# A change to a kernel

A Trainium2 kernel in raw Bass. Each change is traced through the code before it is run; then its result is given, and at the end why.

## The inputs

From the reference program:

~~~python
kernel_name = 'mk_xattn_ffn_d1_seqx_r4_925c16'
~~~

The reference program's inputs, by name, type and shape:

~~~text
x: float32 [32, 128, 1024]
ctx_1024: float32 [32, 128, 256]
L0_xattn_Wq: float32 [128, 128]
L0_xattn_Wk: float32 [128, 128]
L0_xattn_Wv: float32 [128, 128]
L0_xattn_Wskip: float32 [128, 128]
L0_ffn_qweight: int32 [512, 1024]
L0_ffn_scales: float32 [1024, 1]
L0_ffn_zeros: float32 [1024, 1]
L0_ffn_bias: float32 [1024]
~~~

## The kernel

This version passes the check below. Parts that the changes do not touch are left out, as marked.

~~~python
import numpy as np
import concourse.bass as bass
from concourse import mybir
from contextlib import ExitStack
F32 = mybir.dt.float32
F32R = mybir.dt.float32r
F16 = mybir.dt.float16
I32 = mybir.dt.int32
ALU = mybir.AluOpType
ACT = mybir.ActivationFunctionType
AX = mybir.AxisListType
def xattn_ffn_program(nc, x, ctx_in, wq, wk, wv, wskip, qweight, scales, zeros, bias, out):
    B, C, N = x.shape
    M = ctx_in.shape[2]
    OUT = qweight.shape[1]
    P = nc.NUM_PARTITIONS
    HALF = 512
    HALVES = N // HALF
    NT = N // P
    MT = M // P
    CHUNKS = 4
    TPC = NT // CHUNKS
    KT = N // P
    QT = qweight.shape[0] // P
    ZT = OUT // P
    EPS = 1e-5
    XN_SCALE = 1024.0
    P_SCALE = 2.0 ** 14
    V_TOP = 2.0 ** 15
    TINY = 1e-10
    SM_SCALE = 1.0 / float(np.sqrt(np.float32(C)))
    ZP_TERM, BIAS_IN, SEEDS = 8, 10, 11
    ROUND = float(2 ** 23)
    es = ExitStack()
    with es:
        def sb(name, shape, dt=F32):
            return es.enter_context(nc.sbuf_tensor("sb_" + name, shape, dt))
        def pb(name, shape, dt=F32):
            return es.enter_context(nc.psum_tensor("ps_" + name, shape, dt))
        def sem(name):
            return es.enter_context(nc.semaphore("s_" + name))
# ... lines 42 to 44 left out
        KEY, VAL, SKIP = range(3)
        proj = sb("proj", [C, 3, C])
# ... lines 47 to 51 left out
        nib_sb = sb("nib", [P, 2, OUT], I32)
        wf = sb("wf", [P, KT, OUT], F16)
        scale_row = sb("scale_row", [P, OUT])
        zp_sb = sb("zp", [P, 15, ZT])
        zp_small = sb("zp_small", [P, ZT], mybir.dt.uint32)
        seed_src = sb("seed_src", [P, ZT, 4, 32])
        seed_row = sb("seed_row", [P, OUT], F32R)
        seed_l = sb("seed_l", [P, 2, P], F32R)
        rs3 = sb("rs3", [P, 2, 2], F32R)
        x_sb = sb("x", [P, 4, N])
        ctx_sb = sb("ctx", [P, 2, M])
# ... lines 63 to 67 left out
        k_hi, k_lo = (sb(n, [P, 2, M], F32R) for n in ("k_hi", "k_lo"))
# ... lines 69 to 87 left out
        ps_o = [pb(f"o{k}", [P, HALF]) for k in range(HALVES)]
        ps_kv = pb("kv", [P, 2 * M])
        ps_y = [pb(f"y{k}", [P, HALF]) for k in range(HALVES)]
        ps_m = pb("m", [P, HALF])
        x_loaded, ctx_loaded, stored = sems("x_loaded", 4), sems("ctx_loaded", 2), sems("stored", 2)
        wkq_loaded, wvs_loaded = sem("wkq_loaded"), sem("wvs_loaded")
        q_loaded, row_loaded, zs_loaded = sems("q_loaded", QT), sem("row_loaded"), sem("zs_loaded")
        ident_made, ident_zero = sem("ident_made"), sem("ident_zero")
        w_step, w_scaled, proj_done, proj_kept = sem("w_step"), sem("w_scaled"), sem("proj_done"), sem("proj_kept")
        key_done, key_kept, k0_done, xchi0_done, xclo0_done = (sem(n) for n in ("key", "key_kept", "k0", "xchi0", "xclo0"))
        khi_done, klo_done = sem("khi"), sem("klo")
        nib_done, wf_done, zp_step = sem("nib_done"), sem("wf_done"), sem("zp_step")
        src_done, rows_turned, rows_done, seed_made = sem("src"), sem("rows_turned"), sem("rows"), sem("seed_made")
        st1_done, mv1_done, ve1_done, rstd1_done = (sem(n) for n in ("st1", "mv1", "ve1", "rstd1"))
        xc_done, xchi_done, xclo_done = (sem(n) for n in ("xc", "xchi", "xclo"))
        amax_done, kv_done, t_step, kvhi_done, kvlo_done = (sem(n) for n in ("amax", "kv", "t_step", "kvhi", "kvlo"))
        scores_done, max_done, exp_done = sems("scores", CHUNKS), sems("max", CHUNKS), sems("exp", CHUNKS)
# ... lines 105 to 112 left out
        def ran(b, back=0):
            return 0 <= b - back < B
        def nth(k, slots, per=16):
            return (k // slots + 1) * per
        def run_steps(step):
            for t in range(-2, B + 3):
                step(t)
        block = es.enter_context(nc.Block())
        @block.sync
        def _(sp):
# ... lines 123 to 179 left out
                    turn_probs(b, 1)
                if ran(a):
                    turn_xn(a)
            run_steps(step)
            for par in range(2):
                sp.wait_ge(stored[par], 32 * (B // 2))
        @block.gpsimd
        def _(pool):
# ... lines 188 to 192 left out
                               base=0, pattern=[[-1, P]], channel_multiplier=1).then_inc(ident_made, 1)
            pool.wait_ge(ident_made, 2)
            pool.memset(seed_l[:, :, :].bitcast(F32), 0.0).then_inc(seed_made, 1)
            pool.wait_ge(seed_made, 1)
            for k in (2, 3):
                pool.memset(seed_l[32 * k:32 * k + 1, :, :].bitcast(F32), 1.0).then_inc(seed_made, 1)
            pool.wait_ge(seed_made, 3)
            def write_out(c, h):
# ... lines 201 to 206 left out
            def normalise(b, j):
                pool.wait_ge(rsum_done[j], b + 1)
                for t in range(TPC):
                    last = pool.tensor_scalar(prob[:, j, t, :], prob[:, j, t, :], rsum[:, j, t:t + 1], P_SCALE,
                                              ALU.mult, ALU.mult)
                last.then_inc(norm_done[j], 1)
            def inverse_std1(m):
                pool.wait_ge(ve1_done, m + 1)
                if ran(m, 2):
                    pool.wait_ge(kvlo_done, m - 1)
                pool.tensor_tensor(rstd1[:, m % 2:m % 2 + 1], ve1[:, :], neg_half[:, :],
                                   ALU.pow).then_inc(rstd1_done, 1)
            def centred_lo(n, h):
                if h == 0:
                    pool.wait_ge(xchi_done, n)
                cols = slice(h * HALF, (h + 1) * HALF)
                last = pool.tensor_tensor(xc_lo[:, n % 3, cols], xc[:, cols], xc_hi[:, n % 3, cols].bitcast(F32),
                                          ALU.subtract)
                if h == HALVES - 1:
                    last.then_inc(xclo_done, 1)
            def inverse_std2(a):
                pool.wait_ge(ve2_done, a + 1)
                if ran(a, 1):
                    pool.wait_ge(xn_done, a)
                pool.tensor_tensor(rstd2[:, :], ve2[:, :], neg_half[:, :], ALU.pow).then_inc(rstd2_done, 1)
                pool.wait_ge(rstd2_done, a + 1)
                pool.tensor_scalar(nb2[:, :], mv2[:, 0:1], rstd2[:, :], -1.0, ALU.mult,
                                   ALU.mult).then_inc(nb2_done, 1)
            def split_row_sum(a):
                par = a % 2
                pool.wait_ge(xn_done, a + 1)
                if ran(a, 2):
                    pool.wait_ge(rs_loaded[par], nth(a - 2, 2, 48))
                pool.tensor_copy(rs3[:, par, 0:1], rs2[:, :]).then_inc(rshi_done, 1)
                pool.wait_ge(rshi_done, a + 1)
                pool.tensor_tensor(rs3[:, par, 1:2], rs2[:, :], rs3[:, par, 0:1].bitcast(F32),
                                   ALU.subtract).then_inc(rs3_done, 1)
            def xn_low(a):
                pool.wait_ge(xnhi_done, a + 1)
                for k in (0, KT // 2):
                    last = pool.tensor_tensor(xn_lo[:, k:k + KT // 2, :], xn[:, k:k + KT // 2, :],
                                              xn_hi[:, k:k + KT // 2, :], ALU.subtract)
                last.then_inc(xnlo_done, 1)
            def step(t):
                m, n, b, a, c = t + 2, t + 1, t, t - 1, t - 3
                if ran(c):
                    write_out(c, 0)
                    write_out(c, 1)
                if ran(b):
                    normalise(b, 0)
                if ran(m):
                    inverse_std1(m)
                if ran(n) and n > 0:
                    centred_lo(n, 0)
                if ran(b):
                    normalise(b, 1)
                    normalise(b, 2)
                if ran(n) and n > 0:
                    centred_lo(n, 1)
                if ran(a):
                    inverse_std2(a)
                if ran(b):
                    normalise(b, 3)
                if ran(a):
                    split_row_sum(a)
                    xn_low(a)
            run_steps(step)
        @block.scalar
        def _(act):
            for dst, src in ((wk_sb, wk), (wq_sb, wq)):
                act.dma_start(dst[:, :], src).then_inc(wkq_loaded, 16)
            for k, src in ((0, zeros), (1, scales), (BIAS_IN, bias)):
                act.dma_start(zp_sb[:, k, :], src.rearrange("a (p t) -> (a p) t", t=ZT)).then_inc(zs_loaded, 16)
            def keep_projections():
                act.wait_ge(proj_done, 2)
                for k in (VAL, SKIP):
                    act.activation(proj[:, k, :], ps_m[:, (k - VAL) * C:(k - VAL + 1) * C], ACT.Copy,
                                   scale=(1.0, -1.0)[k - VAL]).then_inc(proj_kept, 1)
            def centre(n):
                act.wait_ge(mv1_done, n + 1)
                if ran(n, 1):
                    act.wait_ge(xclo_done, n)
                act.activation(xc[:, :], x_sb[:, n % 4, :], ACT.Identity, bias=mv1[:, 0:1],
                               scale=-1.0).then_inc(xc_done, 1)
            def centred_hi(n):
                act.wait_ge(xc_done, n + 1)
                if ran(n, 3):
                    act.wait_ge(attn_done[1], n - 2)
                act.activation(xc_hi[:, n % 3, :], xc[:, :], ACT.Copy).then_inc(xchi_done, 1)
            def first_centred_hi(h):
                cols = slice(h * HALF, (h + 1) * HALF)
                act.wait_ge(xc_done, 1)
                act.activation(xc_hi[:, 0, cols], xc[:, cols], ACT.Copy).then_inc(xchi0_done, 1)
            def keys_hi(n):
                if n == 0:
                    act.wait_ge(k0_done, 1)
                    act.wait_ge(rstd1_done, 1)
                    act.activation(k_hi[:, 0, :], ps_o[1][:, 0:M], ACT.Copy,
                                   scale=rstd1[:, 0:1]).then_inc(khi_done, 1)
                    return
                act.wait_ge(kv_done, n + 1)
                act.wait_ge(rstd1_done, n + 1)
                if ran(n, 2):
                    act.wait_ge(scores_done[3], n - 1)
                act.activation(k_hi[:, n % 2, :], ps_kv[:, 0:M], ACT.Copy,
                               scale=rstd1[:, n % 2:n % 2 + 1]).then_inc(khi_done, 1)
            def values_hi(n):
                act.wait_ge(t_step, 4 * (n + 1))
                act.wait_ge(kv_done, n + 1)
                if ran(n, 3):
                    act.wait_ge(attn_done[1], n - 2)
                act.activation(wsk_hi[:, n % 3, :], proj[:, SKIP, :], ACT.Copy, scale=sk_scale[:, :])
                act.activation(v_hi[:, n % 3, :], ps_kv[:, M:2 * M], ACT.Copy,
                               scale=v_scale[:, :]).then_inc(kvhi_done, 1)
            def exps(b, j):
                act.wait_ge(max_done[j], b + 1)
                if ran(b, 1):
                    act.wait_ge(plo_done[j // 2], b)
                for t in range(TPC):
                    done = act.activation(prob[:, j, t, :], ps_e[j % 2][:, t, :], ACT.Exp,
                                          bias=neg_max[:, j, t:t + 1], accum_out=esum[:, j, t:t + 1])
                done.then_inc(exp_done[j], 1)
            def probs_hi(b, h):
                act.wait_ge(norm_done[2 * h], b + 1)
                act.wait_ge(norm_done[2 * h + 1], b + 1)
                if ran(b, 1):
                    act.wait_ge(pt_loaded[h], 32 * b)
                act.activation(p_hi[:, h, :, :].rearrange("n k (t m) -> n k t m", m=P),
                               prob[:, 2 * h:2 * h + 2, :, :].rearrange("n j t (k m) -> n k (j t) m", m=P),
                               ACT.Copy).then_inc(phi_done[h], 1)
            def apply_norm2(a):
                act.wait_ge(nb2_done, a + 1)
                if ran(a, 1):
                    act.wait_ge(xnlo_done, a)
                    act.wait_ge(rs3_done, a)
                act.activation(xn[:, :, :].rearrange("c (t e) r -> c t e r", e=2),
                               x1[:, a % 3, :].rearrange("c (t r e) -> c t e r", e=2, r=P),
                               ACT.Identity, bias=nb2[:, :], scale=rstd2[:, :],
                               accum_out=rs2[:, :]).then_inc(xn_done, 1)
            def xn_high(a):
                act.wait_ge(xn_done, a + 1)
                if ran(a, 1):
                    act.wait_ge(xnt_loaded[(a - 1) % 2], nth(a - 1, 2, 32))
                act.activation(xn_hi[:, :, :], xn[:, :, :], ACT.Copy).then_inc(xnhi_done, 1)
            def unpack(k):
                act.wait_ge(nib_done, k + 1)
                act.activation(wf[:, 2 * k, :], nib_sb[:, k % 2, :], ACT.Copy, scale=1.0 / XN_SCALE)
                act.activation(wf[:, 2 * k + 1, :], q_sb[:, k, :], ACT.Copy,
                               scale=1.0 / XN_SCALE).then_inc(wf_done, 1)
            def step(t):
                n, b, a = t + 1, t, t - 1
                if n == 0:
                    centre(0)
                    first_centred_hi(0)
                    keys_hi(0)
                    first_centred_hi(1)
                    keep_projections()
                    values_hi(0)
                elif ran(n):
                    centre(n)
                if ran(b):
                    exps(b, 0)
                if t == 2:
                    unpack(3)
                if ran(n) and n > 0:
                    keys_hi(n)
                    values_hi(n)
                    centred_hi(n)
                if ran(b):
                    exps(b, 1)
                if t in (0, 1):
                    unpack(2 * t)
                if ran(b):
                    exps(b, 2)
                    probs_hi(b, 0)
                    exps(b, 3)
                if ran(a):
                    apply_norm2(a)
                if ran(b):
                    probs_hi(b, 1)
                if ran(a):
                    xn_high(a)
                if t == 0:
                    unpack(1)
            run_steps(step)
        @block.vector
        def _(dve):
            def scale_weights():
                dve.wait_ge(wvs_loaded, 32)
                dve.tensor_reduce(wsum[:, :], wv_sb[:, :], AX.X, ALU.add,
# ... lines 397 to 405 left out
            def stats1(m, h):
                if h == 0:
                    dve.wait_ge(x_loaded[m % 4], nth(m, 4))
                last = dve.bn_stats(st1[:, h, :], x_sb[:, m % 4, h * HALF:(h + 1) * HALF])
                if h == HALVES - 1:
                    last.then_inc(st1_done, 1)
            def aggregate1(m):
                dve.wait_ge(st1_done, m + 1)
                if ran(m, 1):
                    dve.wait_ge(xc_done, m)
                dve.bn_aggr(mv1[:, :], st1[:, :, :]).then_inc(mv1_done, 1)
            def variance1(m):
                dve.wait_ge(mv1_done, m + 1)
                if ran(m, 1):
                    dve.wait_ge(rstd1_done, m)
                dve.tensor_scalar(ve1[:, :], mv1[:, 1:2], EPS, 1.0, ALU.add, ALU.mult).then_inc(ve1_done, 1)
            def context_max(m):
                dve.wait_ge(ctx_loaded[m % 2], nth(m, 2))
                if ran(m, 2):
                    dve.wait_ge(kv_done, m - 1)
                dve.tensor_reduce(amax[:, m % 2:m % 2 + 1], ctx_sb[:, m % 2, :], AX.X, ALU.max,
                                  apply_absolute_value=True).then_inc(amax_done, 1)
# ... lines 428 to 439 left out
            def keep_key():
                dve.wait_ge(key_done, 1)
                dve.tensor_scalar(proj[:, KEY, :], ps_o[0][:, 0:C], -SM_SCALE, None, ALU.mult).then_inc(key_kept, 1)
            def first_centred_lo(h):
                cols = slice(h * HALF, (h + 1) * HALF)
                dve.wait_ge(xchi0_done, h + 1)
                done = dve.tensor_tensor(xc_lo[:, 0, cols], xc[:, cols], xc_hi[:, 0, cols].bitcast(F32), ALU.subtract)
                done.then_inc((xclo0_done, xclo_done)[h], 1)
            def keys_lo(n):
                src = ps_kv if n else ps_o[1]
                dve.wait_ge(khi_done, n + 1)
                dve.scalar_tensor_tensor(k_lo[:, n % 2, :], src[:, 0:M], rstd1[:, n % 2:n % 2 + 1],
                                         k_hi[:, n % 2, :].bitcast(F32), ALU.mult, ALU.subtract).then_inc(klo_done, 1)
            def values_lo(n):
                dve.wait_ge(kvhi_done, n + 1)
                dve.scalar_tensor_tensor(wsk_lo[:, n % 3, :], proj[:, SKIP, :], sk_scale[:, :],
                                         wsk_hi[:, n % 3, :].bitcast(F32), ALU.mult, ALU.subtract)
                dve.scalar_tensor_tensor(v_lo[:, n % 3, :], ps_kv[:, M:2 * M], v_scale[:, :],
                                         v_hi[:, n % 3, :], ALU.mult, ALU.subtract).then_inc(kvlo_done, 1)
            def row_max(b, j):
                dve.wait_ge(scores_done[j], b + 1)
                dve.tensor_reduce(neg_max[:, j, :], ps_e[j % 2][:, :, :], AX.X, ALU.max,
                                  negate=True).then_inc(max_done[j], 1)
            def invert(b, j):
                dve.wait_ge(exp_done[j], b + 1)
                dve.reciprocal(rsum[:, j, :], esum[:, j, :]).then_inc(rsum_done[j], 1)
            def probs_lo(b, h):
                dve.wait_ge(phi_done[h], b + 1)
                dve.tensor_tensor(p_lo[:, h, :, :].rearrange("n k (t m) -> n k t m", m=P),
                                  prob[:, 2 * h:2 * h + 2, :, :].rearrange("n j t (k m) -> n k (j t) m", m=P),
                                  p_hi[:, h, :, :].rearrange("n k (t m) -> n k t m", m=P),
                                  ALU.subtract).then_inc(plo_done[h], 1)
            def residual(a, h):
                cols = slice(h * HALF, (h + 1) * HALF)
                dve.wait_ge(attn_done[h], a + 1)
                if ran(a, 3) and h == 0:
                    dve.wait_ge(out_done[1], a - 2)
                dve.scalar_tensor_tensor(x1[:, a % 3, cols], ps_o[h][:, :], o_scale[:, a % 3:a % 3 + 1],
                                         x_sb[:, a % 4, cols], ALU.mult, ALU.add).then_inc(x1_done[h], 1)
            def stats2(a, h):
                dve.wait_ge(x1_done[h], a + 1)
                last = dve.bn_stats(st2[:, h, :], x1[:, a % 3, h * HALF:(h + 1) * HALF])
                if h == HALVES - 1:
                    last.then_inc(st2_done, 1)
# ... lines 484 to 491 left out
            def scale_product(q, h):
                dve.wait_ge(y_done[h], q + 1)
                if ran(q, 1):
                    dve.wait_ge(out_done[h], q)
                elif h == 0:
                    dve.wait_ge(row_loaded, 16)
                dve.tensor_tensor(prod[:, h, :], ps_y[h][:, :], scale_row[:, h * HALF:(h + 1) * HALF],
                                  ALU.mult).then_inc(prod_done[h], 1)
            def nibbles(k):
                dve.wait_ge(q_loaded[k], 16)
                if k >= 2:
                    dve.wait_ge(wf_done, k - 1)
                dve.tensor_scalar(nib_sb[:, k % 2, :], q_sb[:, k, :], 15, None, ALU.bitwise_and)
                dve.tensor_scalar(q_sb[:, k, :], q_sb[:, k, :], 4, 15, ALU.logical_shift_right,
                                  ALU.bitwise_and).then_inc(nib_done, 1)
            zp_count = [0]
            def link(ins):
                zp_count[0] += 1
                ins.then_inc(zp_step, 1)
                dve.wait_ge(zp_step, zp_count[0])
            def cut(hi, lo, v):
                link(dve.tensor_scalar(hi.bitcast(I32), v.bitcast(I32), -4096, None, ALU.bitwise_and))
                link(dve.tensor_tensor(lo, v, hi, ALU.subtract))
            z, s, recip, quot, qh, ql, sh, sl, rem, tmp = (zp_sb[:, k, :] for k in range(10))
            def zero_point_quotient():
                dve.wait_ge(zs_loaded, 48)
                link(dve.reciprocal(recip, s))
                link(dve.tensor_tensor(quot, z, recip, ALU.mult))
                cut(qh, ql, quot)
                cut(sh, sl, s)
                for n, (u, v) in enumerate(((qh, sh), (qh, sl), (ql, sh), (ql, sl))):
                    link(dve.tensor_tensor(tmp, u, v, ALU.mult))
                    link(dve.tensor_tensor(rem, z if n == 0 else rem, tmp, ALU.subtract))
                link(dve.tensor_tensor(tmp, rem, recip, ALU.mult))
                link(dve.tensor_tensor(quot, quot, tmp, ALU.add))
            def zero_point_factor():
                link(dve.scalar_tensor_tensor(qh, quot, -1.0, quot, ALU.mult, ALU.max))
                link(dve.tensor_scalar(zp_small[:, :], qh, ROUND, None, ALU.is_lt))
                link(dve.tensor_scalar(qh, qh, ROUND, ROUND, ALU.add, ALU.subtract))
                link(dve.tensor_scalar(ql, quot, 0.0, 2.0, ALU.is_ge, ALU.mult))
                link(dve.tensor_scalar(ql, ql, 1.0, None, ALU.subtract))
                link(dve.tensor_tensor(qh, qh, ql, ALU.mult))
                link(dve.copy_predicated(quot, zp_small[:, :], qh))
                link(dve.tensor_scalar(zp_sb[:, ZP_TERM, :], quot, -1.0 / XN_SCALE, None, ALU.mult))
            def seed_sources():
                zs, bs, zh, zl, bh, bl = (zp_sb[:, k, :] for k in (ZP_TERM, BIAS_IN, SEEDS, SEEDS + 1, SEEDS + 2,
                                                                   SEEDS + 3))
                cut(zh, zl, zs)
                link(dve.tensor_tensor(bs, bs, recip, ALU.mult))
                cut(bh, bl, bs)
                for k in range(4):
                    last = dve.tensor_copy(seed_src[:, :, k, :],
                                           zp_sb[:, SEEDS + k, :].unsqueeze(2).broadcast_to((P, ZT, 32)))
                last.then_inc(src_done, 1)
            def seed_rows():
                dve.wait_ge(rows_turned, 2)
                row = seed_row[:, :].rearrange("m (p t) -> m t p", t=ZT)
                for h in range(HALVES):
                    dve.tensor_copy(row[:, 4 * h:4 * h + 4, :],
                                    ps_y[h][:, :].rearrange("m (t p) -> m t p", p=P)).then_inc(rows_done, 1)
            def step(t):
                m, n, b, a, q, c = t + 2, t + 1, t, t - 1, t - 2, t - 3
                if ran(c):
                    scale_product(c, 1)
                if t == -2:
                    stats1(0, 0)
                    stats1(0, 1)
                    aggregate1(0)
                    variance1(0)
                    keep_key()
                    context_max(0)
                    scale_weights()
                    first_centred_lo(0)
                    keys_lo(0)
                    first_centred_lo(1)
                if t == -1:
                    stats1(1, 0)
                    stats1(1, 1)
                    aggregate1(1)
                    variance1(1)
                    context_max(1)
                    value_scale(0)
                    values_lo(0)
                if ran(b):
                    row_max(b, 0)
                if ran(n) and n > 0:
                    value_scale(n)
                if ran(m) and t >= 0:
                    stats1(m, 0)
                    stats1(m, 1)
                    aggregate1(m)
                if ran(b):
                    invert(b, 0)
                if ran(m) and t >= 0:
                    variance1(m)
                if ran(a):
                    residual(a, 0)
# ... lines 589 to 592 left out
                    stats2(a, 0)
                if ran(b):
                    invert(b, 1)
                if ran(n) and n > 0:
                    keys_lo(n)
                    values_lo(n)
                if t in (0, 1):
                    nibbles(2 * t)
                if t == 2:
                    seed_rows()
                if ran(b):
                    invert(b, 2)
                if ran(a):
# ... lines 606 to 611 left out
                if ran(b):
                    invert(b, 3)
                    probs_lo(b, 0)
                if ran(m) and t >= 0:
                    context_max(m)
                if t in (0, 1):
                    nibbles(2 * t + 1)
                if ran(q):
                    scale_product(q, 0)
                if ran(b):
                    probs_lo(b, 1)
                if t == 0:
                    zero_point_quotient()
                if t == 1:
                    zero_point_factor()
                    seed_sources()
            run_steps(step)
        @block.tensor
        def _(pe):
            HI_LO = ((0, 0), (0, 1), (1, 0))
# ... lines 632 to 649 left out
            def scores(b, j):
                if j >= 2:
                    pe.wait_ge(exp_done[j - 2], b + 1)
                elif ran(b, 1):
                    pe.wait_ge(exp_done[j + 2], b)
                for t in range(TPC):
                    cols = slice((j * TPC + t) * P, (j * TPC + t + 1) * P)
                    for i, (s, m) in enumerate(HI_LO):
                        last = pe.matmul(ps_e[j % 2][:, t, :], xc_p[s][:, b % 3, cols], k_p[m][:, b % 2, :],
                                         start=i == 0, stop=i == 2)
                last.then_inc(scores_done[j], 1)
            def keys_values(n):
                pe.wait_ge(ctx_loaded[n % 2], nth(n, 2))
                pe.wait_ge(amax_done, n + 1)
                if ran(n, 1):
                    pe.wait_ge(kvlo_done, n)
                pe.matmul(ps_m[:, HALF - 1:HALF], ones[:, :], amax[:, n % 2:n % 2 + 1], start=True, stop=True)
                if n > 0:
                    pe.matmul(ps_kv[:, 0:M], proj[:, KEY, :], ctx_sb[:, n % 2, :], start=True, stop=True)
                for t in range(MT):
                    last = pe.matmul(ps_kv[:, M + t * P:M + (t + 1) * P], ctx_sb[:, n % 2, t * P:(t + 1) * P],
                                     proj[:, VAL, :], start=True, stop=True)
                last.then_inc(kv_done, 1)
            def skip_attend(a, h):
                cols = slice(h * HALF, (h + 1) * HALF)
                if ran(a, 1):
                    pe.wait_ge(x1_done[h], a)
# ... lines 677 to 684 left out
            def ffn(q, h):
# ... lines 686 to 699 left out
                    pe.wait_ge(rs_loaded[par], nth(q, 2, 48))
                pe.matmul(ps_y[h][:, :], seed_l[:, par, :], seed_row[:, h * HALF:(h + 1) * HALF],
                          start=False, stop=True).then_inc(y_done[h], 1)
            def step(t):
                n, b, a, q = t + 1, t, t - 1, t - 2
                if ran(b):
                    pe.wait_ge(klo_done, b + 1)
                    if b == 0:
                        pe.wait_ge(xclo0_done, 1)
                    else:
                        pe.wait_ge(xclo_done, b + 1)
                    scores(b, 0)
                if t == -1:
                    pe.wait_ge(proj_kept, 2)
                if ran(n):
                    keys_values(n)
                if ran(a):
                    skip_attend(a, 0)
                if ran(b):
                    scores(b, 1)
                    if b == 0:
                        pe.wait_ge(xclo_done, 1)
                    scores(b, 2)
                if t == 2:
                    turn_seed_rows(0)
                    turn_seed_rows(1)
                if ran(a):
                    skip_attend(a, 1)
                if ran(b):
                    scores(b, 3)
                if ran(q):
                    ffn(q, 0)
                    ffn(q, 1)
            run_steps(step)
_INS = ["x", "ctx_1024", "L0_xattn_Wq", "L0_xattn_Wk", "L0_xattn_Wv", "L0_xattn_Wskip",
        "L0_ffn_qweight", "L0_ffn_scales", "L0_ffn_zeros", "L0_ffn_bias"]
def kernel(**inputs):
# ... lines 737 to 740 left out
    for name in _INS:
# ... lines 742 to 745 left out
        args.append(nc.dram_tensor(f"in_{name}_dram", a.shape, mybir.dt.from_np(a.dtype), kind="ExternalInput").ap())
    shape = inputs["x"].shape
    out = nc.dram_tensor("out_dram", shape, mybir.dt.float32, kind="ExternalOutput").ap()
# ... lines 749 to 752 left out
~~~

## The check

Each version is built for the chip and then run in the instruction-level simulator with its race detector on. The run must end, and the outputs must be finite and agree with the reference within bounds. A version can fail by a data race, a semaphore race, a deadlock, NaN or inf, wrong values, a read of memory that it has not written, or a refusal by the build. The simulator fills memory that was never written with NaN and refuses most reads of bytes that still belong to an earlier tile.

## Change 1, to the kernel above

~~~diff
--- before.py
+++ after.py
@@ -29,7 +29,7 @@
     V_TOP = 2.0 ** 15
     TINY = 1e-10
     SM_SCALE = 1.0 / float(np.sqrt(np.float32(C)))
-    ZP_TERM, BIAS_IN, SEEDS = 8, 10, 11
+    ZERO, SCALE, RECIP, QUOT, SPLIT, PRODS, REM, TMP, WORK, TERMS, SEEDS = 0, 1, 2, 3, 4, 8, 12, 13, 14, 16, 18
     ROUND = float(2 ** 23)
     es = ExitStack()
     with es:
@@ -52,8 +52,8 @@
         nib_sb = sb("nib", [P, 2, OUT], I32)
         wf = sb("wf", [P, KT, OUT], F16)
         scale_row = sb("scale_row", [P, OUT])
-        zp_sb = sb("zp", [P, 15, ZT])
-        zp_small = sb("zp_small", [P, ZT], mybir.dt.uint32)
+        zp_sb = sb("zp", [P, 22, ZT])
+        bias_sb = sb("bias", [P, ZT])
         seed_src = sb("seed_src", [P, ZT, 4, 32])
         seed_row = sb("seed_row", [P, OUT], F32R)
         seed_l = sb("seed_l", [P, 2, P], F32R)
@@ -95,6 +95,7 @@
         ident_made, ident_zero = sem("ident_made"), sem("ident_zero")
         w_step, w_scaled, proj_done, proj_kept = sem("w_step"), sem("w_scaled"), sem("proj_done"), sem("proj_kept")
         key_done, key_kept, k0_done, xchi0_done, xclo0_done = (sem(n) for n in ("key", "key_kept", "k0", "xchi0", "xclo0"))
+        k1_done, recip_done = sem("k1"), sem("recip")
         khi_done, klo_done = sem("khi"), sem("klo")
         nib_done, wf_done, zp_step = sem("nib_done"), sem("wf_done"), sem("zp_step")
         src_done, rows_turned, rows_done, seed_made = sem("src"), sem("rows_turned"), sem("rows"), sem("seed_made")
@@ -114,8 +115,8 @@
             return 0 <= b - back < B
         def nth(k, slots, per=16):
             return (k // slots + 1) * per
-        def run_steps(step):
-            for t in range(-2, B + 3):
+        def run_steps(step, first):
+            for t in range(first, B + 3):
                 step(t)
         block = es.enter_context(nc.Block())
         @block.sync
@@ -180,7 +181,7 @@
                     turn_probs(b, 1)
                 if ran(a):
                     turn_xn(a)
-            run_steps(step)
+            run_steps(step, -1)
             for par in range(2):
                 sp.wait_ge(stored[par], 32 * (B // 2))
         @block.gpsimd
@@ -193,7 +194,9 @@
                                base=0, pattern=[[-1, P]], channel_multiplier=1).then_inc(ident_made, 1)
             pool.wait_ge(ident_made, 2)
             pool.memset(seed_l[:, :, :].bitcast(F32), 0.0).then_inc(seed_made, 1)
+            pool.memset(seed_src[:, :, :, :], 0.0).then_inc(zp_step, 1)
             pool.wait_ge(seed_made, 1)
+            pool.wait_ge(zp_step, 1)
             for k in (2, 3):
                 pool.memset(seed_l[32 * k:32 * k + 1, :, :].bitcast(F32), 1.0).then_inc(seed_made, 1)
             pool.wait_ge(seed_made, 3)
@@ -247,6 +250,74 @@
                     last = pool.tensor_tensor(xn_lo[:, k:k + KT // 2, :], xn[:, k:k + KT // 2, :],
                                               xn_hi[:, k:k + KT // 2, :], ALU.subtract)
                 last.then_inc(xnlo_done, 1)
+            zp_count = [1]
+            def link(ins):
+                zp_count[0] += 1
+                ins.then_inc(zp_step, 1)
+                pool.wait_ge(zp_step, zp_count[0])
+            def zp(k, n=1):
+                return zp_sb[:, k:k + n, :]
+            def split(hi, lo, v, tmp):
+                link(pool.tensor_scalar(tmp, v, 4097.0, None, ALU.mult))
+                link(pool.tensor_tensor(hi, tmp, v, ALU.subtract))
+                link(pool.tensor_tensor(hi, tmp, hi, ALU.subtract))
+                link(pool.tensor_tensor(lo, v, hi, ALU.subtract))
+            def zero_point_quotient():
+                pool.wait_ge(zs_loaded, 48)
+                split(zp(SPLIT + 2), zp(SPLIT + 3), zp(SCALE), zp(TMP))
+                pool.wait_ge(recip_done, 1)
+                link(pool.tensor_tensor(zp(QUOT), zp(ZERO), zp(RECIP), ALU.mult))
+                split(zp(SPLIT), zp(SPLIT + 1), zp(QUOT), zp(TMP))
+                link(pool.tensor_tensor(zp(PRODS, 4).rearrange("p (u v) t -> p u v t", v=2),
+                                        zp(SPLIT, 2).unsqueeze(2).broadcast_to((P, 2, 2, ZT)),
+                                        zp(SPLIT + 2, 2).unsqueeze(1).broadcast_to((P, 2, 2, ZT)), ALU.mult))
+                for k in range(4):
+                    link(pool.tensor_tensor(zp(REM), zp(REM if k else ZERO), zp(PRODS + k), ALU.subtract))
+                link(pool.tensor_tensor(zp(TMP), zp(REM), zp(RECIP), ALU.mult))
+                link(pool.tensor_tensor(zp(QUOT), zp(QUOT), zp(TMP), ALU.add))
+            def zero_point_rounding():
+                size, sign, small = zp(WORK), zp(WORK + 1), zp(TMP)
+                link(pool.tensor_scalar(sign, zp(QUOT), 0.0, 2.0, ALU.is_ge, ALU.mult))
+                link(pool.tensor_scalar(sign, sign, 1.0, None, ALU.subtract))
+                link(pool.tensor_tensor(size, zp(QUOT), sign, ALU.mult))
+                link(pool.tensor_scalar(small, size, ROUND, None, ALU.is_lt))
+                link(pool.tensor_scalar(size, size, ROUND, None, ALU.add))
+                link(pool.tensor_scalar(size, size, ROUND, None, ALU.subtract))
+                link(pool.tensor_tensor(size, size, sign, ALU.mult))
+                link(pool.tensor_tensor(size, size, zp(QUOT), ALU.subtract))
+                link(pool.tensor_tensor(size, size, small, ALU.mult))
+                link(pool.tensor_tensor(zp(QUOT), zp(QUOT), size, ALU.add))
+            def seed_sources():
+                link(pool.tensor_scalar(zp(TERMS), zp(QUOT), -1.0 / XN_SCALE, None, ALU.mult))
+                link(pool.tensor_tensor(zp(TERMS + 1), bias_sb[:, :].unsqueeze(1), zp(RECIP), ALU.mult))
+                terms = zp_sb[:, SEEDS:SEEDS + 4, :].rearrange("p (v s) t -> p v s t", s=2)
+                split(terms[:, :, 0, :], terms[:, :, 1, :], zp(TERMS, 2), zp(WORK, 2))
+                pool.tensor_copy(seed_src[:, :, :, 0:2],
+                                 zp(SEEDS, 4).rearrange("p k t -> p t k").unsqueeze(3)
+                                 .broadcast_to((P, ZT, 4, 2))).then_inc(src_done, 1)
+            def run_in():
+                inverse_std1(0)
+                zero_point_quotient()
+                inverse_std1(1)
+                normalise(0, 0)
+                normalise(0, 1)
+                centred_lo(1, 0)
+                normalise(0, 2)
+                centred_lo(1, 1)
+                normalise(0, 3)
+                zero_point_rounding()
+                inverse_std1(2)
+                normalise(1, 0)
+                centred_lo(2, 0)
+                normalise(1, 1)
+                centred_lo(2, 1)
+                inverse_std1(3)
+                normalise(1, 2)
+                normalise(1, 3)
+                seed_sources()
+                inverse_std2(0)
+                split_row_sum(0)
+                xn_low(0)
             def step(t):
                 m, n, b, a, c = t + 2, t + 1, t, t - 1, t - 3
                 if ran(c):
@@ -256,12 +327,12 @@
                     normalise(b, 0)
                 if ran(m):
                     inverse_std1(m)
-                if ran(n) and n > 0:
+                if ran(n):
                     centred_lo(n, 0)
                 if ran(b):
                     normalise(b, 1)
                     normalise(b, 2)
-                if ran(n) and n > 0:
+                if ran(n):
                     centred_lo(n, 1)
                 if ran(a):
                     inverse_std2(a)
@@ -270,13 +341,14 @@
                 if ran(a):
                     split_row_sum(a)
                     xn_low(a)
-            run_steps(step)
+            run_in()
+            run_steps(step, 2)
         @block.scalar
         def _(act):
             for dst, src in ((wk_sb, wk), (wq_sb, wq)):
                 act.dma_start(dst[:, :], src).then_inc(wkq_loaded, 16)
-            for k, src in ((0, zeros), (1, scales), (BIAS_IN, bias)):
-                act.dma_start(zp_sb[:, k, :], src.rearrange("a (p t) -> (a p) t", t=ZT)).then_inc(zs_loaded, 16)
+            for dst, src in ((zp_sb[:, ZERO, :], zeros), (zp_sb[:, SCALE, :], scales), (bias_sb[:, :], bias)):
+                act.dma_start(dst, src.rearrange("a (p t) -> (a p) t", t=ZT)).then_inc(zs_loaded, 16)
             def keep_projections():
                 act.wait_ge(proj_done, 2)
                 for k in (VAL, SKIP):
@@ -304,7 +376,10 @@
                     act.activation(k_hi[:, 0, :], ps_o[1][:, 0:M], ACT.Copy,
                                    scale=rstd1[:, 0:1]).then_inc(khi_done, 1)
                     return
-                act.wait_ge(kv_done, n + 1)
+                if n == 1:
+                    act.wait_ge(k1_done, 1)
+                else:
+                    act.wait_ge(kv_done, n + 1)
                 act.wait_ge(rstd1_done, n + 1)
                 if ran(n, 2):
                     act.wait_ge(scores_done[3], n - 1)
@@ -353,42 +428,65 @@
                 act.activation(wf[:, 2 * k, :], nib_sb[:, k % 2, :], ACT.Copy, scale=1.0 / XN_SCALE)
                 act.activation(wf[:, 2 * k + 1, :], q_sb[:, k, :], ACT.Copy,
                                scale=1.0 / XN_SCALE).then_inc(wf_done, 1)
+            def run_in():
+                centre(0)
+                first_centred_hi(0)
+                keys_hi(0)
+                first_centred_hi(1)
+                keep_projections()
+                centre(1)
+                exps(0, 0)
+                exps(0, 1)
+                centred_hi(1)
+                exps(0, 2)
+                probs_hi(0, 0)
+                exps(0, 3)
+                keys_hi(1)
+                values_hi(0)
+                probs_hi(0, 1)
+                centre(2)
+                exps(1, 0)
+                centred_hi(2)
+                exps(1, 1)
+                values_hi(1)
+                unpack(0)
+                exps(1, 2)
+                probs_hi(1, 0)
+                exps(1, 3)
+                unpack(1)
+                keys_hi(2)
+                values_hi(2)
+                probs_hi(1, 1)
+                apply_norm2(0)
+                xn_high(0)
             def step(t):
                 n, b, a = t + 1, t, t - 1
-                if n == 0:
-                    centre(0)
-                    first_centred_hi(0)
-                    keys_hi(0)
-                    first_centred_hi(1)
-                    keep_projections()
-                    values_hi(0)
-                elif ran(n):
+                if ran(n):
                     centre(n)
                 if ran(b):
                     exps(b, 0)
-                if t == 2:
-                    unpack(3)
-                if ran(n) and n > 0:
+                if ran(n):
                     keys_hi(n)
                     values_hi(n)
                     centred_hi(n)
                 if ran(b):
                     exps(b, 1)
-                if t in (0, 1):
-                    unpack(2 * t)
+                if t == 2:
+                    unpack(2)
                 if ran(b):
                     exps(b, 2)
                     probs_hi(b, 0)
                     exps(b, 3)
+                if t == 2:
+                    unpack(3)
                 if ran(a):
                     apply_norm2(a)
                 if ran(b):
                     probs_hi(b, 1)
                 if ran(a):
                     xn_high(a)
-                if t == 0:
-                    unpack(1)
-            run_steps(step)
+            run_in()
+            run_steps(step, 2)
         @block.vector
         def _(dve):
             def scale_weights():
@@ -504,85 +602,93 @@
                 dve.tensor_scalar(nib_sb[:, k % 2, :], q_sb[:, k, :], 15, None, ALU.bitwise_and)
                 dve.tensor_scalar(q_sb[:, k, :], q_sb[:, k, :], 4, 15, ALU.logical_shift_right,
                                   ALU.bitwise_and).then_inc(nib_done, 1)
-            zp_count = [0]
-            def link(ins):
-                zp_count[0] += 1
-                ins.then_inc(zp_step, 1)
-                dve.wait_ge(zp_step, zp_count[0])
-            def cut(hi, lo, v):
-                link(dve.tensor_scalar(hi.bitcast(I32), v.bitcast(I32), -4096, None, ALU.bitwise_and))
-                link(dve.tensor_tensor(lo, v, hi, ALU.subtract))
-            z, s, recip, quot, qh, ql, sh, sl, rem, tmp = (zp_sb[:, k, :] for k in range(10))
-            def zero_point_quotient():
+            def scale_inverse():
                 dve.wait_ge(zs_loaded, 48)
-                link(dve.reciprocal(recip, s))
-                link(dve.tensor_tensor(quot, z, recip, ALU.mult))
-                cut(qh, ql, quot)
-                cut(sh, sl, s)
-                for n, (u, v) in enumerate(((qh, sh), (qh, sl), (ql, sh), (ql, sl))):
-                    link(dve.tensor_tensor(tmp, u, v, ALU.mult))
-                    link(dve.tensor_tensor(rem, z if n == 0 else rem, tmp, ALU.subtract))
-                link(dve.tensor_tensor(tmp, rem, recip, ALU.mult))
-                link(dve.tensor_tensor(quot, quot, tmp, ALU.add))
-            def zero_point_factor():
-                link(dve.scalar_tensor_tensor(qh, quot, -1.0, quot, ALU.mult, ALU.max))
-                link(dve.tensor_scalar(zp_small[:, :], qh, ROUND, None, ALU.is_lt))
-                link(dve.tensor_scalar(qh, qh, ROUND, ROUND, ALU.add, ALU.subtract))
-                link(dve.tensor_scalar(ql, quot, 0.0, 2.0, ALU.is_ge, ALU.mult))
-                link(dve.tensor_scalar(ql, ql, 1.0, None, ALU.subtract))
-                link(dve.tensor_tensor(qh, qh, ql, ALU.mult))
-                link(dve.copy_predicated(quot, zp_small[:, :], qh))
-                link(dve.tensor_scalar(zp_sb[:, ZP_TERM, :], quot, -1.0 / XN_SCALE, None, ALU.mult))
-            def seed_sources():
-                zs, bs, zh, zl, bh, bl = (zp_sb[:, k, :] for k in (ZP_TERM, BIAS_IN, SEEDS, SEEDS + 1, SEEDS + 2,
-                                                                   SEEDS + 3))
-                cut(zh, zl, zs)
-                link(dve.tensor_tensor(bs, bs, recip, ALU.mult))
-                cut(bh, bl, bs)
-                for k in range(4):
-                    last = dve.tensor_copy(seed_src[:, :, k, :],
-                                           zp_sb[:, SEEDS + k, :].unsqueeze(2).broadcast_to((P, ZT, 32)))
-                last.then_inc(src_done, 1)
+                dve.reciprocal(zp_sb[:, RECIP, :], zp_sb[:, SCALE, :]).then_inc(recip_done, 1)
             def seed_rows():
                 dve.wait_ge(rows_turned, 2)
                 row = seed_row[:, :].rearrange("m (p t) -> m t p", t=ZT)
                 for h in range(HALVES):
                     dve.tensor_copy(row[:, 4 * h:4 * h + 4, :],
                                     ps_y[h][:, :].rearrange("m (t p) -> m t p", p=P)).then_inc(rows_done, 1)
+            def run_in():
+                stats1(0, 0)
+                stats1(0, 1)
+                aggregate1(0)
+                variance1(0)
+                keep_key()
+                context_max(0)
+                scale_weights()
+                first_centred_lo(0)
+                keys_lo(0)
+                first_centred_lo(1)
+                stats1(1, 0)
+                stats1(1, 1)
+                aggregate1(1)
+                row_max(0, 0)
+                variance1(1)
+                context_max(1)
+                row_max(0, 1)
+                scale_inverse()
+                invert(0, 0)
+                value_scale(0)
+                invert(0, 1)
+                row_max(0, 2)
+                row_max(0, 3)
+                invert(0, 2)
+                stats1(2, 0)
+                probs_lo(0, 0)
+                invert(0, 3)
+                stats1(2, 1)
+                keys_lo(1)
+                aggregate1(2)
+                values_lo(0)
+                variance1(2)
+                row_max(1, 0)
+                probs_lo(0, 1)
+                row_max(1, 1)
+                invert(1, 0)
+                value_scale(1)
+                nibbles(0)
+                residual(0, 0)
+                invert(1, 1)
+                context_max(2)
+                values_lo(1)
+                row_max(1, 2)
+                row_max(1, 3)
+                stats2(0, 0)
+                nibbles(1)
+                invert(1, 2)
+                stats1(3, 0)
+                stats1(3, 1)
+                aggregate1(3)
+                variance1(3)
+                value_scale(2)
+                residual(0, 1)
+                probs_lo(1, 0)
+                invert(1, 3)
+                stats2(0, 1)
+                aggregate2(0)
+                keys_lo(2)
+                values_lo(2)
+                context_max(3)
+                nibbles(2)
+                probs_lo(1, 1)
             def step(t):
                 m, n, b, a, q, c = t + 2, t + 1, t, t - 1, t - 2, t - 3
                 if ran(c):
                     scale_product(c, 1)
-                if t == -2:
-                    stats1(0, 0)
-                    stats1(0, 1)
-                    aggregate1(0)
-                    variance1(0)
-                    keep_key()
-                    context_max(0)
-                    scale_weights()
-                    first_centred_lo(0)
-                    keys_lo(0)
-                    first_centred_lo(1)
-                if t == -1:
-                    stats1(1, 0)
-                    stats1(1, 1)
-                    aggregate1(1)
-                    variance1(1)
-                    context_max(1)
-                    value_scale(0)
-                    values_lo(0)
                 if ran(b):
                     row_max(b, 0)
-                if ran(n) and n > 0:
+                if ran(n):
                     value_scale(n)
-                if ran(m) and t >= 0:
+                if ran(m):
                     stats1(m, 0)
                     stats1(m, 1)
                     aggregate1(m)
                 if ran(b):
                     invert(b, 0)
-                if ran(m) and t >= 0:
+                if ran(m):
                     variance1(m)
                 if ran(a):
                     residual(a, 0)
@@ -593,12 +699,11 @@
                     stats2(a, 0)
                 if ran(b):
                     invert(b, 1)
-                if ran(n) and n > 0:
+                if ran(n):
                     keys_lo(n)
                     values_lo(n)
-                if t in (0, 1):
-                    nibbles(2 * t)
                 if t == 2:
+                    nibbles(3)
                     seed_rows()
                 if ran(b):
                     invert(b, 2)
@@ -612,20 +717,14 @@
                 if ran(b):
                     invert(b, 3)
                     probs_lo(b, 0)
-                if ran(m) and t >= 0:
+                if ran(m):
                     context_max(m)
-                if t in (0, 1):
-                    nibbles(2 * t + 1)
                 if ran(q):
                     scale_product(q, 0)
                 if ran(b):
                     probs_lo(b, 1)
-                if t == 0:
-                    zero_point_quotient()
-                if t == 1:
-                    zero_point_factor()
-                    seed_sources()
-            run_steps(step)
+            run_in()
+            run_steps(step, 2)
         @block.tensor
         def _(pe):
             HI_LO = ((0, 0), (0, 1), (1, 0))
@@ -664,12 +763,15 @@
                 if ran(n, 1):
                     pe.wait_ge(kvlo_done, n)
                 pe.matmul(ps_m[:, HALF - 1:HALF], ones[:, :], amax[:, n % 2:n % 2 + 1], start=True, stop=True)
-                if n > 0:
+                if n > 1:
                     pe.matmul(ps_kv[:, 0:M], proj[:, KEY, :], ctx_sb[:, n % 2, :], start=True, stop=True)
                 for t in range(MT):
                     last = pe.matmul(ps_kv[:, M + t * P:M + (t + 1) * P], ctx_sb[:, n % 2, t * P:(t + 1) * P],
                                      proj[:, VAL, :], start=True, stop=True)
                 last.then_inc(kv_done, 1)
+            def second_keys():
+                pe.wait_ge(ctx_loaded[1], 16)
+                pe.matmul(ps_kv[:, 0:M], proj[:, KEY, :], ctx_sb[:, 1, :], start=True, stop=True).then_inc(k1_done, 1)
             def skip_attend(a, h):
                 cols = slice(h * HALF, (h + 1) * HALF)
                 if ran(a, 1):
@@ -700,25 +802,40 @@
                     pe.wait_ge(rs_loaded[par], nth(q, 2, 48))
                 pe.matmul(ps_y[h][:, :], seed_l[:, par, :], seed_row[:, h * HALF:(h + 1) * HALF],
                           start=False, stop=True).then_inc(y_done[h], 1)
+            def keys_ready(b):
+                pe.wait_ge(klo_done, b + 1)
+                pe.wait_ge(xclo_done, b + 1)
+            def run_in():
+                pe.wait_ge(klo_done, 1)
+                pe.wait_ge(xclo0_done, 1)
+                scores(0, 0)
+                scores(0, 1)
+                pe.wait_ge(proj_kept, 2)
+                keys_values(0)
+                second_keys()
+                pe.wait_ge(xclo_done, 1)
+                scores(0, 2)
+                scores(0, 3)
+                keys_ready(1)
+                scores(1, 0)
+                scores(1, 1)
+                keys_values(1)
+                skip_attend(0, 0)
+                scores(1, 2)
+                scores(1, 3)
+                keys_values(2)
+                skip_attend(0, 1)
             def step(t):
                 n, b, a, q = t + 1, t, t - 1, t - 2
                 if ran(b):
-                    pe.wait_ge(klo_done, b + 1)
-                    if b == 0:
-                        pe.wait_ge(xclo0_done, 1)
-                    else:
-                        pe.wait_ge(xclo_done, b + 1)
+                    keys_ready(b)
                     scores(b, 0)
-                if t == -1:
-                    pe.wait_ge(proj_kept, 2)
                 if ran(n):
                     keys_values(n)
                 if ran(a):
                     skip_attend(a, 0)
                 if ran(b):
                     scores(b, 1)
-                    if b == 0:
-                        pe.wait_ge(xclo_done, 1)
                     scores(b, 2)
                 if t == 2:
                     turn_seed_rows(0)
@@ -730,7 +847,8 @@
                 if ran(q):
                     ffn(q, 0)
                     ffn(q, 1)
-            run_steps(step)
+            run_in()
+            run_steps(step, 2)
 _INS = ["x", "ctx_1024", "L0_xattn_Wq", "L0_xattn_Wk", "L0_xattn_Wv", "L0_xattn_Wskip",
         "L0_ffn_qweight", "L0_ffn_scales", "L0_ffn_zeros", "L0_ffn_bias"]
 def kernel(**inputs):
~~~

### Trace

1. Hunks in order.
- Constants: new `zp_sb` row indices; `zp_sb` grows from 15 to 22 rows; `zp_small` goes; `bias_sb` is added.
- Semaphores `k1_done` and `recip_done` are new. `run_steps` takes a first index; SP starts at -1.
- Pool: memset of all of `seed_src`; the zero-point arithmetic moves here from Vector; new `run_in`, then steps from 2.
- Scalar: DMA targets change; `keys_hi(1)` waits on `k1_done`; `run_in`; unpacks move.
- Vector: `scale_inverse`, `run_in`; `nibbles(3)` moves to t=2.
- PE: `keys_values` writes keys only for n>1; `second_keys`; `keys_ready`; `run_in`.

2. Are any calls lost or doubled? Steps from t=2 do m=4, n=3, b=2, a=1, q=0.
- Vector `run_in` has stats1, aggregate1, variance1 and context_max for 0..3, value_scale, keys_lo and values_lo for 0..2, row_max, invert and probs_lo for 0 and 1, residual and stats2 for 0 with aggregate2(0), and nibbles 0..2.
- Scalar has centre, keys_hi and values_hi 0..2, centred_hi 1..2, exps and probs_hi 0..1, norm 0, unpack 0..1.
- Pool has std1 0..3, normalise 0..1, centred_lo 1..2, std2 and xn_low for 0.
- PE has scores 0..1, keys_values 0..2, skip_attend 0.
Every sequence joins its successor at t=2.

3. `zp_sb` rows: SPLIT 4..7, PRODS 8..11, REM 12, TMP 13, WORK 14..15, TERMS 16..17, SEEDS 18..21. All lie inside 22 and are disjoint. The growth is seven rows of ZT=8 floats, 224 bytes; `bias_sb` replaces `zp_small` byte for byte. Rows 0 and 1 and `bias_sb` are written by the three DMAs; both readers wait for the full `zs_loaded` 48. RECIP is written by Vector, and Pool waits `recip_done` 1 before its first read.

4. Are the Pool operands legal? All are SBUF fp32. PRODS is viewed [P,2,2,8]; its inputs [P,2,1,8] and [P,1,2,8] broadcast to that shape. The bias term is [P,1,8] against `zp(TERMS + 1)` [P,1,8]. The final copy has three free dims, 8,4,2, on both sides. No Pool operand is in PSUM, which the Trainium skill forbids to GPSIMD.

5. Pool order. `link` begins from `zp_count = [1]` because the `seed_src` memset gave increment 1, waited for by `pool.wait_ge(zp_step, 1)`. Each later link waits for its own count, and only Pool increments `zp_step` now. The copy into `seed_src` follows the completed memset and completed splits; `src_done` comes from the copy.

6. Does the arithmetic hold? Multiplying by 4097 and subtracting gives a high part of 12 significant bits and an exact low part, so the four products are exact as with the old mask. Rounding: size is |q|; adding then subtracting 2^23 rounds; `size*sign - q` is multiplied by small (1 or 0) and added to q. The difference is exact, so q becomes the rounded value, or stays put when large. TMP as `small` is dead from the quotient. Terms order: v=0 zero point, v=1 bias, giving zh, zl, bh, bl at SEEDS..+3, the old order.

7. Only columns 0:2 of each 32 are filled. After the turn, rows 32k and 32k+1 hold term k and the others zero. `seed_l` has ones in rows 64 and 96 alone from the visible code, so bias hi and lo are taken once. Rows for the row sum arrive by 48 counts, three DMAs, consistent with hi and lo at rows 0, 1 and hi at 32; these lines, in turn_xn, are left out. Two columns match `rs3`'s two values. Uncovered rows are zero, not NaN.

8. PSUM `ps_kv` (one bank at M=256). `second_keys` writes columns 0:M after `keys_values(0)`. Could Scalar be reading columns M:2M then, on the same bank? `values_hi(0)` follows `keys_hi(1)`, which waits `k1_done` 1. Vector's `values_lo(0)` follows `keys_lo(1)`, behind `khi_done` 2. So no reader overlaps the write. `keys_values(1)` waits `kvlo_done` 1, given after keys_lo(1) and values_lo(0); it leaves the keys alone. `keys_values(2)` waits `kvlo_done` 2.

9. One pairing remains: `keys_lo(1)` on Vector may read while `values_hi(0)` on Scalar reads the same bank. The Trainium skill counts two readers as a collision on silicon. The starting kernel has this pair for every n>0 (`values_hi(n)` directly after `keys_hi(n)`, `keys_lo(n)` on `khi_done`), and it went through this same checker; the change adds no new kind of pair.

10. Slot reuse. `keys_hi(2)` into slot 0 waits `scores_done[3]` 1. `inverse_std1(2)` waits `kvlo_done` 1, `(3)` waits 2, and keys_lo(1) precedes both. `row_max(1,0)` rewrites neg_max after scores(1,0), behind `exp_done[2]` 1, hence after exps(0,0). exps(1,0) waits `plo_done[0]` 1, covering prob, p_hi and, through norm, esum. value_scale(1) and (2) follow values_lo(0) and (1) in Vector order, and the latter waited for `kvhi_done`. Ctx slot 1 is read by second_keys before `kv_done` 2 on PE.

11. Deadlock walk, first part. PE scores(0,0) and (0,1) need klo 1 and xclo0 1; columns up to 511 are in half 0. Vector passes variance1(1) on rstd1 1, then row_max(0,1), then scale_inverse; Pool waits for recip with only inverse_std1(0) owed, already given. Scalar centre(1) needs mv1 2 and xclo 1, both earlier on Vector. PE scores(0,2) needs exp[0] 1. Vector probs_lo(0,0) needs norms 0 and 1: Pool has both rsums. invert(0,3) then frees normalise(0,3). keys_lo(1) needs k1 and rstd1 2: given.

12. Second part. scores(1,0) needs klo 2, xclo 2, exp[2] 1: given. value_scale(1) needs kv 2, behind kvlo 1: given. residual(0,0) needs the turned probabilities of batch 0, whose plo both precede. Pool inverse_std1(3) needs ve1 4, behind row_max(1,3) and invert(1,2); Scalar exps(1,2) needs nib 1 and t_step 8 only. value_scale(2) needs keys_values(2): kvlo 2, amax 3, both earlier. probs_hi(1,1) needs normalise(1,3), behind invert(1,3), earlier. At t=2 unpack(3) needs nib 4; nibbles(3) needs wf 2, from unpack(1). No cycle.

13. SP: its step t=-2 is dropped, and its load lines, with turn_probs, turn_xn, value_scale, skip_attend, aggregate2, ffn and turn_seed_rows, are left out; whether t=-2 did anything cannot be told. `context_max(3)` still lies between probs_lo(1,0) and probs_lo(1,1).

14. Weighing: no fault found. The riskiest new access is `second_keys` into the bank of the values; it closes by `act.wait_ge(k1_done, 1)` ahead of `values_hi(0)`. The remaining doubt is the unseen SP code. The forecast is a pass.

Verdict before the run: it passes the check (chance of passing: 80 in 100).

### Result

The version failed with a data race.

~~~text
PsumBankConflict: PSUM bank conflict (core 0): DVE READ(ps_kv) and the earlier Activation READ(ps_kv) both use PSUM bank 4, partitions 0-31, and nothing orders them: the earlier instruction is Activation instruction #25 and engine DVE is only synchronized with Activation instructions through #23.
Prior Instruction I-2187 : ACT Activation out=[dt.float16@sb_v_hi_set:[[768, 128], [1, 256]]] in=[dt.float32@ps_kv_set+256:[[512, 128], [1, 256]], 0, dt.float32@sb_v_scale_set:[[1, 128], [1, 1]], 0] func=ActivationFunctionType.Copy  update:S[s_kvhi]++1
Current Instruction I-3692 : DVE TensorScalarPtr wait:S[s_khi]>=2 out=[dt.float32r@sb_k_lo_set+256:[[512, 128], [1, 256]]] in=[dt.float32@ps_kv_set:[[512, 128], [1, 256]], dt.float32@sb_rstd1_set+1:[[2, 128], [1, 1]], dt.float32@sb_k_hi_set+256:[[512, 128], [1, 256]]] op0=AluOpType.mult reverse0=False op1=AluOpType.subtract reverse1=False apply_transpose=False is_tensor_scalar_addr=False is_scalar_tensor_tensor=True is_tensor_tensor_scan=False negate_second_output=False  update:S[s_klo]++1
~~~

## Trying a fix

Step 9 names this pair but excuses it. Instruction #25 is `values_hi(0)`; the `s_khi` >=2 reader is `keys_lo(1)`, which covers Activation only through #23. `keys_lo` needs the matching `kvhi_done`: 1 for n=1, n + 1 for later n, where the same pair is unordered too.

~~~diff
--- before.py
+++ after.py
@@ -547,4 +547,6 @@
                 src = ps_kv if n else ps_o[1]
                 dve.wait_ge(khi_done, n + 1)
+                if n > 0:
+                    dve.wait_ge(kvhi_done, n + 1 if n > 1 else 1)
                 dve.scalar_tensor_tensor(k_lo[:, n % 2, :], src[:, 0:M], rstd1[:, n % 2:n % 2 + 1],
                                          k_hi[:, n % 2, :].bitcast(F32), ALU.mult, ALU.subtract).then_inc(klo_done, 1)
~~~

Both Activation reads of `ps_kv` now finish before the Vector reads. The next `kvhi_done` increment waits through `kv_done` for `kvlo_done`, after `keys_lo`, so no count races. `values_hi` needs no `klo_done` of its batch, and `value_scale` comes earlier, so no cycle appears. For n > 1, `values_lo` already waits for the same count next. The risk is a fault hidden behind this one, likely in left-out SP or `value_scale` lines. Chance of passing: 80 in 100.

The patched version passed the check.

The run confirms that the added waits order `values_hi` before `keys_lo`; the patched version was not run on a chip. This cures the fault and keeps `run_in`, giving up overlap of those reads for n=1 and n=2. "the same pair is unordered too" holds only for n=2: from n=3, `invert(b, 1)` already waits for an exp behind `values_hi(n)`, so the wait adds no order there. No run tested n=2 alone. "`values_hi` needs no `klo_done` of its batch" is false for n=1 of the waits followed through PE: `values_hi(1)` waits for `kv_done` 2, and `keys_values(1)` follows `keys_ready(1)`, which waits for `klo_done` 2. No cycle appears because `keys_lo(1)` waits only for `values_hi(0)`; a wait for `kvhi_done` 2 there would deadlock.

## Why change 1 failed

The deciding rule is the one that the message applies and the Trainium skill's PSUM page states: two engines on one bank and quadrant must be ordered, reads against reads and disjoint columns included. Before the change, `exps(b, 1)` followed `values_hi(n)` on Scalar, and `invert(b, 1)` waited for it ahead of `keys_lo(n)`. The results on a chip could be wrong (not run): when such reads overlap, the skill reports `PSUM_COLLISION`, status 1004 and mostly wrong data.

The trace in hindsight. Step 9 closed the pair because the starting kernel "has this pair for every n>0". It assumed that the same adjacent calls meant the same ordering. The new `run_in` places `exps(0, 1)` and even `exps(0, 3)` before `keys_hi(1)`, so the chain through `exp_done[1]` is gone. The same check on batch 2 shows `exps(1, 3)` before `keys_hi(2)`. Steps from t=2 keep the chain, so the patched version needed its new wait for n=1 and n=2 alone.

Step 14 then ranked `second_keys` as the riskiest access and called no fault found. Step 12 is also incomplete: `exps(1,2)` needs `max_done[2]` 2 and `plo_done[1]` 1 besides the counts it lists; both are reachable, so its conclusion stands.

To carry over. When a change reorders calls on two engines that read or write one PSUM bank in the same quadrant, find the semaphore chain that kept the accesses apart before and check it again for each reordered batch. An order may have come from an unrelated wait such as `invert(b, 1)`.
